# Pool engine's edge-gather loop and the SBUF scratch declared for it

A Trainium2 kernel in raw Bass, reviewed for correctness before it was run.

## The reference

~~~python
import numpy as np
import jax
import jax.numpy as jnp
def _softmax(x, axis=-1):
    return jax.nn.softmax(x, axis=axis)
def _gelu(x):
    return jax.nn.gelu(x, approximate=True)
def _silu(x):
    return jax.nn.silu(x)
def _sigmoid(x):
    return jax.nn.sigmoid(x)
def _layernorm(x, axis=-1, eps=1e-05):
    m = jnp.mean(x, axis=axis, keepdims=True)
    v = jnp.var(x, axis=axis, keepdims=True)
    return (x - m) / jnp.sqrt(v + eps)
def _scatter_add(tgt, idx, src, axis=0):
    return tgt.at[idx].add(src)
def _segment_sum(src, seg, n):
    return jax.ops.segment_sum(src, seg, n)
kernel_name = 'mk_gps_d1_gnn_r16_6e3821'
def setup_inputs(seed: int=0):
    np.random.seed(seed)
    _w = jnp.asarray
    def _rec_inputs():
        import jax
        import jax.numpy as jnp
        _gk = jax.random.key(seed)
        x = -0.000202 + 1 * jax.random.normal(jax.random.fold_in(_gk, 1), (6250, 256), jnp.float32)
        _s = jax.random.randint(jax.random.fold_in(_gk, 2), (50000,), 0, 6250, jnp.int32)
        _d = jax.random.randint(jax.random.fold_in(_gk, 3), (50000,), 0, 6250, jnp.int32)
        _loop = jnp.arange(6250, dtype=jnp.int32)
        src = jnp.concatenate([_s, _d, _loop])
        dst = jnp.concatenate([_d, _s, _loop])
        _o = jnp.argsort(dst, stable=True)
        src = src[_o]
        dst = dst[_o]
        edge_attr_64 = 0.000283511 + 1.00007 * jax.random.normal(jax.random.fold_in(_gk, 11), (106250, 64), jnp.float32)
        return (x, src, dst, edge_attr_64)
    x, src, dst, edge_attr_64 = _rec_inputs()
    def _L0_gnn_setup():
        import jax, jax.numpy as jnp
        import numpy as np
        N_NODES = 25000
        N_EDGES = 18750
        D_NODE = 256
        D_EDGE = 64
        LN_EPS = 0.001
        key = jax.random.key(seed)
        k1, k2, k3, k4 = jax.random.split(key, 4)
        node_features = jax.random.normal(k1, (N_NODES, D_NODE), dtype=jnp.float32)
        edge_index = jax.random.randint(k2, (2, N_EDGES), 0, N_NODES, dtype=jnp.int32)
        edge_features = jax.random.normal(k3, (N_EDGES, D_EDGE), dtype=jnp.float32)
        W = jax.random.normal(k4, (D_NODE + D_EDGE, D_NODE), dtype=jnp.float32) * (1.0 / np.sqrt(D_NODE + D_EDGE))
        b = jnp.zeros((D_NODE,), dtype=jnp.float32)
        gamma = jnp.ones((D_NODE,), dtype=jnp.float32)
        beta = jnp.zeros((D_NODE,), dtype=jnp.float32)
        return {'node_features': node_features, 'edge_index': edge_index, 'edge_features': edge_features, 'W': W, 'b': b, 'gamma': gamma, 'beta': beta}
    _L0_gnn_all = _L0_gnn_setup()
    _L0_gnn_in = {k: v for k, v in _L0_gnn_all.items() if k in ('W', 'b', 'gamma', 'beta')}
    del _L0_gnn_all
    def _L0_mix_setup():
        import jax, jax.numpy as jnp
        import numpy as np
        HEADS = 8
        DIM_HEAD = 64
        EPS = 1e-05
        def _inst_norm_lastdim(t):
            mu = jnp.mean(t, axis=-1, keepdims=True)
            var = jnp.mean(jnp.square(t - mu), axis=-1, keepdims=True)
            return (t - mu) * jax.lax.rsqrt(var + EPS)
        key = jax.random.key(seed)
        k1, k2, k3, k4 = jax.random.split(key, 4)
        b, n, dim = (4, 512, 256)
        inner = HEADS * DIM_HEAD
        x = jax.random.normal(k1, (b, n, dim), dtype=jnp.float32)
        Wqkv = jax.random.normal(k2, (3 * inner, dim), dtype=jnp.float32) * (1.0 / np.sqrt(dim))
        Wout = jax.random.normal(k3, (dim, inner), dtype=jnp.float32) * (1.0 / np.sqrt(inner))
        bout = jax.random.normal(k4, (dim,), dtype=jnp.float32) * 0.01
        return {'x': x, 'Wqkv': Wqkv, 'Wout': Wout, 'bout': bout}
    _L0_mix_all = _L0_mix_setup()
    _L0_mix_in = {k: v for k, v in _L0_mix_all.items() if k in ('Wqkv', 'Wout', 'bout')}
    del _L0_mix_all
    def _L0_ffn_setup():
        import jax, jax.numpy as jnp
        import numpy as np
        B, K, D = (512, 16, 256)
        E = 32
        H = int(D * 0.25)
        key = jax.random.key(seed)
        ks = jax.random.split(key, 7)
        d_rs = D ** (-0.5)
        h_rs = H ** (-0.5)
        x = jax.random.normal(ks[0], (B, K, D), dtype=jnp.float32)
        router_w = jax.random.uniform(ks[1], (E, D), jnp.float32, -d_rs, d_rs)
        router_b = jax.random.uniform(ks[2], (E,), jnp.float32, -d_rs, d_rs)
        W1 = jax.random.uniform(ks[3], (E, D, H), jnp.float32, -h_rs, h_rs)
        b1 = jax.random.uniform(ks[4], (E, H), jnp.float32, -h_rs, h_rs)
        W2 = jax.random.uniform(ks[5], (E, H, D), jnp.float32, -d_rs, d_rs)
        b2 = jax.random.uniform(ks[6], (E, D), jnp.float32, -d_rs, d_rs)
        return {'x': x, 'router_w': router_w, 'router_b': router_b, 'W1': W1, 'b1': b1, 'W2': W2, 'b2': b2}
    _L0_ffn_all = _L0_ffn_setup()
    _L0_ffn_in = {k: v for k, v in _L0_ffn_all.items() if k in ('router_w', 'router_b', 'W1', 'b1', 'W2', 'b2')}
    del _L0_ffn_all
    return {'x': x, 'src': src, 'dst': dst, 'edge_attr_64': edge_attr_64, 'L0_gnn_W': _L0_gnn_in['W'], 'L0_gnn_b': _L0_gnn_in['b'], 'L0_gnn_gamma': _L0_gnn_in['gamma'], 'L0_gnn_beta': _L0_gnn_in['beta'], 'L0_mix_Wqkv': _L0_mix_in['Wqkv'], 'L0_mix_Wout': _L0_mix_in['Wout'], 'L0_mix_bout': _L0_mix_in['bout'], 'L0_ffn_router_w': _L0_ffn_in['router_w'], 'L0_ffn_router_b': _L0_ffn_in['router_b'], 'L0_ffn_W1': _L0_ffn_in['W1'], 'L0_ffn_b1': _L0_ffn_in['b1'], 'L0_ffn_W2': _L0_ffn_in['W2'], 'L0_ffn_b2': _L0_ffn_in['b2']}
def reference(x, src, dst, edge_attr_64, L0_gnn_W, L0_gnn_b, L0_gnn_gamma, L0_gnn_beta, L0_mix_Wqkv, L0_mix_Wout, L0_mix_bout, L0_ffn_router_w, L0_ffn_router_b, L0_ffn_W1, L0_ffn_b1, L0_ffn_W2, L0_ffn_b2):
    import jax
    import jax.numpy as jnp
    def _L0_gnn_ref(node_features, edge_index, edge_features, W, b, gamma, beta):
        import jax, jax.numpy as jnp
        import numpy as np
        N_NODES = 25000
        N_EDGES = 18750
        D_NODE = 256
        D_EDGE = 64
        LN_EPS = 0.001
        source = edge_index[0]
        target = edge_index[1]
        msgs = jnp.concatenate([node_features[source], edge_features], axis=-1)
        msgs = jax.nn.silu(msgs @ W + b)
        out = jax.ops.segment_sum(msgs, target, num_segments=node_features.shape[0])
        mean = jnp.mean(out, axis=-1, keepdims=True)
        var = jnp.mean(jnp.square(out - mean), axis=-1, keepdims=True)
        out = (out - mean) * jax.lax.rsqrt(var + LN_EPS) * gamma + beta
        return out
    def _L0_mix_ref(x, Wqkv, Wout, bout):
        import jax, jax.numpy as jnp
        import numpy as np
        HEADS = 8
        DIM_HEAD = 64
        EPS = 1e-05
        def _inst_norm_lastdim(t):
            mu = jnp.mean(t, axis=-1, keepdims=True)
            var = jnp.mean(jnp.square(t - mu), axis=-1, keepdims=True)
            return (t - mu) * jax.lax.rsqrt(var + EPS)
        b, n, dim = x.shape
        qkv = jnp.einsum('bnc,fc->bnf', x, Wqkv)
        q, k, v = jnp.split(qkv, 3, axis=-1)
        def to_heads(t):
            return t.reshape(b, n, HEADS, DIM_HEAD).transpose(0, 2, 1, 3)
        q, k, v = (to_heads(q), to_heads(k), to_heads(v))
        k = _inst_norm_lastdim(k)
        v = _inst_norm_lastdim(v)
        dots = jnp.einsum('bhnd,bhne->bhde', k, v)
        out = jnp.einsum('bhnd,bhde->bhne', q, dots) / n
        out = out.transpose(0, 2, 1, 3).reshape(b, n, HEADS * DIM_HEAD)
        return jnp.einsum('bnf,cf->bnc', out, Wout) + bout
    def _L0_ffn_ref(x, router_w, router_b, W1, b1, W2, b2):
        import jax, jax.numpy as jnp
        import numpy as np
        B, K, D = (512, 16, 256)
        E = 32
        H = int(D * 0.25)
        xf = x.reshape(-1, D)
        logits = xf @ router_w.T + router_b
        idx = jnp.argmax(logits, axis=-1)
        w1t = jnp.take(W1, idx, axis=0)
        h = jnp.einsum('nd,ndh->nh', xf, w1t) + jnp.take(b1, idx, axis=0)
        h = jax.nn.relu(h)
        w2t = jnp.take(W2, idx, axis=0)
        out = jnp.einsum('nh,nhd->nd', h, w2t) + jnp.take(b2, idx, axis=0)
        out = jax.nn.relu(out)
        return out.reshape(x.shape)
    edge_index = jnp.stack([src, dst])
    xn = _layernorm(x, axis=-1)
    x = x + _L0_gnn_ref(xn, edge_index, edge_attr_64, L0_gnn_W, L0_gnn_b, L0_gnn_gamma, L0_gnn_beta) + _L0_mix_ref(xn[None], L0_mix_Wqkv, L0_mix_Wout, L0_mix_bout)[0]
    x = x + _L0_ffn_ref(_layernorm(x, axis=-1)[None], L0_ffn_router_w, L0_ffn_router_b, L0_ffn_W1, L0_ffn_b1, L0_ffn_W2, L0_ffn_b2)[0]
    return x
_drawn_inputs = setup_inputs
def setup_inputs(seed=0):
    import zlib
    import numpy as np
    out = dict(_drawn_inputs(seed))
    spreads = {'L0_gnn_b': (0.0, 0.1), 'L0_gnn_gamma': (1.0, 0.2), 'L0_gnn_beta': (0.0, 0.1)}
    factors = {'L0_mix_bout': 5.808, 'L0_ffn_b1': 8.0, 'L0_ffn_b2': 3.477}
    for name, (base, spread) in spreads.items():
        noise = np.random.default_rng([zlib.crc32(name.encode()), seed]).standard_normal(out[name].shape)
        drawn = base * np.exp(spread * noise) if base else spread * noise
        out[name] = jnp.asarray(drawn.astype(out[name].dtype))
    for name, factor in factors.items():
        out[name] = (out[name] * factor).astype(out[name].dtype)
    return out
~~~

## The kernel before

This version passed the check below.

Parts that the change does not touch are left out, as marked.

~~~python
from contextlib import ExitStack
import numpy as np
import concourse.bass as bass
from concourse import mybir
ALU = mybir.AluOpType
ACT = mybir.ActivationFunctionType
AX = mybir.AxisListType
F32 = mybir.dt.float32
F32R = mybir.dt.float32r
I32 = mybir.dt.int32
P = 128
N_NODES = 6250
D = 256
KC = D // P
N_EDGES = 106250
D_EDGE = 64
NT = -(-N_NODES // P)
X_LOADS = [(0, 2), (2, 7)] + [(t, t + 7) for t in range(7, NT, 7)]
assert X_LOADS[-1][1] == NT
STORE = 4
STORES = -(-NT // STORE)
XT_PARTS, Y_PARTS = 3, 3
WINDOW = 32
GROUPS = P // WINDOW
QUADS = 3
PAIR = GROUPS // 2
TILES = GROUPS * QUADS
GROUP_EDGES = QUADS * P
SUPER_EDGES = GROUPS * GROUP_EDGES
NS = 2 * -(-N_EDGES // (2 * SUPER_EDGES))
NI = NS // 2
LAST_GROUPS = -(-(N_EDGES - (NS - 1) * SUPER_EDGES) // GROUP_EDGES)
assert 0 < LAST_GROUPS <= GROUPS
NC = NS * QUADS
RING_CHUNKS = 10
RAW_CHUNKS = 5
RAW = RAW_CHUNKS * GROUPS
RAW_GROUP = 8
A_TILES = NT + RAW
RAW_LOADS = [(t, min(t + RAW_GROUP, A_TILES)) for t in range(NT, A_TILES, RAW_GROUP)]
A_LOADS = X_LOADS + RAW_LOADS
RAW_STATS = 40
SS_LAG = 2
KV = 3
KV_UNITS = 2 * NT
KV_AT = 4
CB = 3
CN = NT // CB
C_LAST = NT - CB * (CN - 1)
C_FIRST = NI - CN
STEPS = 2 * QUADS
HEADS = 8
DH = 64
INNER = HEADS * DH
PAIRS = INNER // P
EXPERTS = 32
HID = 64
MEAN, RSTD, NODE = D, D + 1, D + 2
ROW = D + 4
PACK = KC * HID + D + 1
PICK = KC * HID + D
SLOT_TILES = (NT * P + EXPERTS * (P - 1)) // P
PAD_DST = 1 << 20
NO_NODE = 1 << 20
LN_EPS = 1e-5
GNN_EPS = 1e-3
HEAD_EPS = LN_EPS
def program(nc, x, attr, src, dst, base_group, base_row, w_gnn, b_gnn, gamma, beta, wq, wk_t, wv_t,
            wout_t, bout, router_t, router_b, experts, out):
    with ExitStack() as ctx:
        def sb(name, shape, dt=F32):
            return ctx.enter_context(nc.sbuf_tensor(name, shape, dt))
        def sem(name):
            return ctx.enter_context(nc.semaphore(name))
        y_dram = nc.dram_tensor("y_dram", [NT * P, D], F32).ap()
        xt_dram = nc.dram_tensor("xt_dram", [NT, P, D], F32).ap()
        sorted_in = nc.dram_tensor("sorted_in", [SLOT_TILES * P, ROW], F32).ap()
# ... lines 78 to 81 left out
        banks = ctx.enter_context(nc.psum_tensor("banks", [P, 8, 512], F32))
# ... lines 83 to 139 left out
        N_CONSTS = 9
# ... lines 141 to 237 left out
        S = Semaphores()
# ... lines 239 to 242 left out
        EMPTIED = 5
        EMPTIES = SLOT_TILES // EMPTIED
        assert SLOT_TILES == EMPTIED * EMPTIES
        packs = acc.rearrange("p t d -> p (t d)")[:, 0:EXPERTS * PICK].rearrange("p (e n) -> p e n", n=PICK)
        AT_ONCE = 8
        PACK_LOADS = 3 * (EXPERTS // AT_ONCE)
        BLOCKS = P // EXPERTS
# ... lines 250 to 461 left out
            dve.wait_ge(S.bases_summed, k + 1)
            dve.tensor_copy(c_buf.bases[:, :], bases_region).then_inc(S.bases_read, 1)
            dve.wait_ge(S.bases_read, k + 1)
            dve.wait_ge(S.new_made, k + 1)
            dve.tensor_tensor(c_buf.step[:, :], c_buf.bases[0:EXPERTS, 0:1], c_buf.pages[:, 0:1], ALU.subtract).then_inc(S.step_made, 1)
            dve.wait_ge(S.step_made, k * 2 + 1)
            dve.tensor_tensor(c_buf.step[:, :], c_buf.step[:, :], c_buf.old[:, :], ALU.subtract).then_inc(S.step_made, 1)
            dve.wait_ge(S.step_made, k * 2 + 2)
            if later(k):
                dve.wait_ge(S.offsets_summed, k)
            for c, value in enumerate((c_buf.pages[:, 0:1], c_buf.step[:, :], c_buf.old[:, :])):
                ins = dve.tensor_scalar(c_buf.spread[:, c, :], ident[0:EXPERTS, 0:EXPERTS], value, None, ALU.mult)
            ins.then_inc(S.spread_made, 1)
            dve.scalar_tensor_tensor(out=c_buf.grown[:, :], in0=c_buf.new[:, :], scalar=0.0, in1=c_buf.step[:, :], op0=ALU.is_gt, op1=ALU.mult)
            dve.scalar_tensor_tensor(out=c_buf.owner_work[:, :], in0=c_buf.page_iota[:, :], scalar=c_buf.bases[:, 1:2], in1=owner[:, :],
                                     op0=ALU.is_ge, op1=ALU.subtract)
            dve.wait_ge(S.spread_made, k + 1)
            dve.tensor_copy(c_buf.pages[:, :], c_buf.pages_after[:, 0:1].to_broadcast([EXPERTS, 2])).then_inc(S.paged, 1)
            dve.wait_ge(S.paged, k * 2 + 1)
            dve.tensor_tensor(c_buf.old[:, :], c_buf.old[:, :], c_buf.grown[:, :], ALU.add)
            dve.scalar_tensor_tensor(out=owner[:, :], in0=c_buf.page_iota[:, :], scalar=c_buf.bases[:, 0:1], in1=c_buf.owner_work[:, :],
                                     op0=ALU.is_ge, op1=ALU.subtract).then_inc(S.paged, 1)
            dve.wait_ge(S.paged, k * 2 + 2)
        def c_slots(dve, n, k, m=CB):
            def link(ins, i):
                ins.then_inc(S.slot_steps, 1)
                dve.wait_ge(S.slot_steps, k * 5 + i)
            wide = [P, m, EXPERTS]
            work, ranks = c_buf.work[:, 0:m, :], c_buf.ranks[:, 0:m, :]
            dve.wait_ge(S.offsets_summed, k + 1)
            dve.tensor_scalar(c_buf.offsets[:, :, :], offsets_region.rearrange("p (c e) -> p c e", c=3), float(P), None, ALU.mult).then_inc(S.offsets_read, 1)
            dve.wait_ge(S.offsets_read, k + 1)
            dve.wait_ge(S.ranks_read, k + 1)
            link(dve.tensor_tensor(work, ranks, c_buf.offsets[:, 0:1, :].to_broadcast(wide), ALU.is_ge), 1)
            link(dve.tensor_tensor(work, work, c_buf.offsets[:, 1:2, :].to_broadcast(wide), ALU.mult), 2)
            link(dve.tensor_tensor(work, work, c_buf.offsets[:, 2:3, :].to_broadcast(wide), ALU.add), 3)
            link(dve.tensor_tensor(work, work, ranks, ALU.add), 4)
            dve.tensor_tensor(work, work, onehot[:, bass.ds(n * CB, m), :], ALU.mult).then_inc(S.slot_steps, 1)
            dve.wait_ge(S.slot_steps, k * 5 + 5)
            dve.tensor_reduce(c_buf.slot_f[:, 0:m], work, AX.X, ALU.add).then_inc(S.slots_made, 1)
            dve.wait_ge(S.slots_made, k * 2 + 1)
            dve.tensor_copy(slot_i[:, bass.ds(n * CB, m)], c_buf.slot_f[:, 0:m]).then_inc(S.slots_made, 1)
        CLEARS = 4
        def c_clear(dve, done):
            dve.memset(owner[:, :], 0.0).then_inc(done, 1)
            dve.memset(c_buf.pages[:, :], 0.0).then_inc(done, 1)
            dve.memset(c_buf.old[:, :], 0.0).then_inc(done, 1)
            dve.tensor_scalar(c_buf.counted[:, :], reversed_iota[:, :], 0.0, None, ALU.mult).then_inc(done, 1)
        def c_pe(pe, n, k, m=CB):
            pe.wait_ge(S.offsets_read, k)
            c_mix(pe, n, k, list(part_of(1, m)) + [0, 1], m)
            c_turn(pe, k, m)
            c_logits(pe, k, m)
            c_count(pe, n, k, m)
            c_after(pe, k)
            c_bases(pe, k)
            c_spread(pe, k)
        def c_act(act, k, m=CB):
            c_root(act, k, 0, m)
            c_root(act, k, 1, m)
            for part in range(2):
                c_copy(act, k, part, m)
        def c_dve(dve, n, k, m=CB):
            c_rows_bias(dve, k, m)
            c_moments(dve, n, k, 0, m)
            c_centre(dve, n, k, m)
            c_sum(dve, n, k, m)
            c_moments(dve, n, k, 1, m)
            c_norm(dve, n, k, m)
            c_choose(dve, n, k, m)
            c_pages(dve, k)
            c_ranks(dve, n, k, m)
            c_offsets(dve, k)
            c_slots(dve, n, k, m)
        with ExitStack() as ctx_b:
            def sb_b(name, shape, dt=F32):
                return ctx_b.enter_context(nc.sbuf_tensor(name, shape, dt))
            w_edge = sb_b("w_edge", [P, D])
            attr_sb = sb_b("attr_sb", [P, 2, QUADS, PAIR, P])
            msg = sb_b("msg", [P, RING_CHUNKS, GROUPS, D])
            ring = msg.rearrange("p c g d -> p (c g d)")
            Y_RING, XN_RING, XT_RING = 12, 4, 12
            WARM_UP = 8
            assert RAW_CHUNKS * GROUPS + Y_RING <= RING_CHUNKS * GROUPS
            y = ring[:, RAW * D:(RAW + Y_RING) * D].rearrange("p (t d) -> p t d", d=D)
            xn = node_work[:, 0:XN_RING, :]
            xt = node_work[:, XN_RING:XN_RING + XT_RING, :]
            mask = sb_b("mask", [P, 2, TILES, WINDOW])
            place_mask = sb_b("place_mask", [P, 2, 2 * P])
            window = sb_b("window", [P, 2, D])
            w_node = place_mask
            b_rows = window[:, 0, :]
            mask_space = mask.rearrange("p h t w -> p (h t w)")
            stats = mask_space[:, 0:A_TILES * 6].rearrange("p (t f) -> p t f", f=6)
            moments = mask_space[:, A_TILES * 6:A_TILES * 8].rearrange("p (t f) -> p t f", f=2)
            rstd = mask_space[:, A_TILES * 8:A_TILES * 9]
            shift = mask_space[:, A_TILES * 9:A_TILES * 10]
            RAW_AT = NT + 1 - RAW
            raw_landed = [sem(f"raw_landed{i}") for i in range(len(RAW_LOADS))]
            def stats_at(i, t):
                lo, hi = A_LOADS[i]
                return max(0, lo - 8 + (t - lo) // 2) if t < NT else RAW_STATS + (t - NT) // 2
            def average_at(i):
                lo, hi = A_LOADS[i]
                return max(0, lo - 5) if lo < NT else stats_at(i, hi - 1)
            def scale_at(i):
                lo, hi = A_LOADS[i]
                return lo - 3 if lo < NT else average_at(i) + 2
            def x_of(t):
                return x_all[:, t, :] if t < NT else acc[:, RAW_AT + t - NT, :]
            def gathers_of(n):
                if n < RAW_CHUNKS:
                    return 0
                return GROUPS if n < NC - QUADS else LAST_GROUPS
            head_var = sb_b("head_var", [P, 2 * HEADS])
            kv_scale = sb_b("kv_scale", [P, HEADS])
            wkv_mean = sb_b("wkv_mean", [P, KC * 2 * HEADS])
            b_steps = sem("b_steps")
            w_edge_landed = sem("w_edge_landed")
            attr_landed = [sem(f"attr_landed{h}") for h in range(2)]
            kv_xt_landed = [sem(f"kv_xt_landed{r}") for r in range(KV)]
            gathered = [sem(f"gathered{c}") for c in range(RING_CHUNKS)]
            edge_summed = sem("edge_summed")
            msg_added = sem("msg_added")
            silu_done = sem("silu_done")
            segments_summed = sem("segments_summed")
            mask_made = sem("mask_made")
            place_made = sem("place_made")
            window_copied = sem("window_copied")
            placed = sem("placed")
            acc_added = sem("acc_added")
            centred_weights = sem("centred_weights")
            kv_multiplied = sem("kv_multiplied")
            kv_copied = sem("kv_copied")
            squared = sem("squared")
            var_summed = sem("var_summed")
            heads_rooted = sem("heads_rooted")
            heads_inverted = sem("heads_inverted")
            scale_made = sem("scale_made")
            v_scaled = sem("v_scaled")
            dots_done = sem("dots_done")
            dots_masked = sem("dots_masked")
            dots_out_summed = sem("dots_out_summed")
            dots_out_copied = sem("dots_out_copied")
            w_mix_summed = sem("w_mix_summed")
            w_mix_made = sem("w_mix_made")
            c_ready = sem("c_ready")
            miss_found = sem("miss_found")
            miss_known = sem("miss_known")
            MASK_DOTS = KV_UNITS + KV_AT + 5
            MIX_DOTS = MASK_DOTS + 2
            MIX_WEIGHTS = MIX_DOTS + 2
            FIND_MISSED = C_FIRST * STEPS
            assert MIX_WEIGHTS + 1 < FIND_MISSED
            def batch_at(n, after):
                n -= (C_FIRST + 1) * STEPS + after
                return n // STEPS if n % STEPS == 0 and 0 <= n // STEPS < CN - 1 else None
            def supertile_at(n, after):
                return (n - after) // QUADS if (n - after) % QUADS == 0 and 0 <= (n - after) // QUADS < NS else None
            PLACE, COPY_WINDOW, ADD_BLOCK = 5, 4, 6
            RING = 16
            HALF = RING // 2
            LOAD = 4
            PICKED = 4
            ITERS = SLOT_TILES // RING
            assert SLOT_TILES == ITERS * RING
            MAIN = ITERS - 1
            tile_expert = sb_b("tile_expert", [P, SLOT_TILES], I32)
            reused = 0
            def in_ring(shape):
                nonlocal reused
                begin, reused = reused, reused + int(np.prod(shape))
                assert reused <= RING_CHUNKS * GROUPS * D
                names = "abc"[:len(shape)]
                return ring[:, begin:reused].rearrange(f"p ({' '.join(names)}) -> p {' '.join(names)}", **dict(zip(names[1:], shape[1:])))
            slot_rows = in_ring([RING, ROW])
            weights = in_ring([PICKED, 2, PICK])
            node = sb_b("node", [P, HALF], I32)
            assert C_LAST == 4
            slot_xf = c_buf.xf.rearrange("p (q a) d -> p q a d", a=2)
            slot_xt = c_buf.xf_t.rearrange("p (q a) d -> p q a d", a=2)
            hidden_t = in_ring([2, P])
            result = in_ring([HALF, D])
            chosen_pairs = sb_b("chosen_pairs", [P, SLOT_TILES // 2])
            spare = onehot.rearrange("p t e -> p (t e)")
            chosen_rows = spare[:, 0:PICKED * P].rearrange("p (q e) -> p q e", e=P)
            b2_split = spare[:, PICKED * P:PICKED * P + D]
            b1_pairs = sb_b("b1_pairs", [P, SLOT_TILES // 2])
            more_f = sb_b("more_f", [P, 1])
            more_i = sb_b("more_i", [P, 1], I32)
            d_steps = sem("d_steps")
            pages_summed = sem("pages_summed")
            experts_known = sem("experts_known")
            biases_made = sem("biases_made")
            chosen_spread = sem("chosen_spread")
            b1_summed = sem("b1_summed")
            b1_made = sem("b1_made")
            rows_landed = [sem(f"rows_landed{part}") for part in range(RING // LOAD)]
            result_stored = [sem(f"result_stored{q}") for q in range(HALF // 2)]
            weights_picked = sem("weights_picked")
            slots_normed = sem("slots_normed")
            slots_turned = sem("slots_turned")
            slots_t_made = sem("slots_t_made")
            hidden_summed = sem("hidden_summed")
            hidden_t_made = sem("hidden_t_made")
            result_summed = sem("result_summed")
            result_made = sem("result_made")
            def run_sync(sp, begin, end, done=0):
                def load(i, part, first=False):
                    if not first:
                        sp.wait_ge(result_made, (i + done) * HALF + (part + 1) * LOAD // 2 - HALF)
                    sp.dma_start(slot_rows[:, part * LOAD:(part + 1) * LOAD, :],
                                 slot_tiles[:, bass.ds(i * RING + part * LOAD, LOAD), :]).then_inc(rows_landed[part], 16)
                for part in range(RING // LOAD):
                    load(begin, part, first=(begin + done == 0))
                if begin + 1 < end:
                    with sp.Fori(begin + 1, end) as i:
                        for part in range(RING // LOAD):
                            load(i, part)
            def run_pool(pool, begin, end, done=0):
                with pool.Fori(begin, end) as i:
                    for c in range(RING):
                        if c % 2 == 0:
                            pool.wait_ge(result_made, (i + done) * HALF + c // 2 + 1)
                            pool.sem_inc(tick, 1)
                        pool.indirect_dma_start(out, bass.IndirectOffsetOnAxis(ap=node[:, c % HALF:c % HALF + 1], axis=0), result[:, c % HALF, :], None,
                                                bounds_check=NT * P - 1, oob_is_err=False).then_inc(result_stored[c % HALF // 2], 16)
                for q in range(HALF // 2):
                    pool.wait_ge(result_stored[q], 2 * 2 * 16 * (end + done))
            def run_tensor(pe, begin, end, done=0):
                def turn(i, q, first=False):
# ... lines 693 to 778 left out
            def run_vector(dve, begin, end, done=0):
# ... lines 780 to 803 left out
                LAG = 3
# ... lines 805 to 872 left out
            with nc.Block(no_gpsimd_drain=True) as block:
# ... lines 874 to 889 left out
                        sp.wait_ge(xt_made, hi)
                        sp.dma_start(xt_tiles[:, lo:hi, :], xt[:, lo % XT_RING:lo % XT_RING + hi - lo, :]).then_inc(xt_stored[m % XT_PARTS], 16)
                    def store_y(m):
                        lo, hi = m * STORE, min(m * STORE + STORE, NT)
                        sp.wait_ge(y_made, hi)
                        sp.dma_start(y_tiles[:, lo:hi, :], y[:, lo % Y_RING:lo % Y_RING + hi - lo, :]).then_inc(y_stored[m % Y_PARTS], 16)
                    sp.dma_start(w_node[:, :, :], w_gnn[0:D, :].rearrange("(k p) n -> p k n", p=P)).then_inc(first_landed, 16)
                    sp.dma_start(b_rows[:, :], b_gnn.to_broadcast([P, D])).then_inc(first_landed, 16)
                    for m in range(STORES - 2):
                        store_xt(m)
                        store_y(m)
                        if m == STORES // 2:
                            for a in range(2):
                                sp.dma_start(w_edge[a * D_EDGE:(a + 1) * D_EDGE, :], w_gnn[D:D + D_EDGE, :]).then_inc(w_edge_landed, 16)
                            load(0)
                    store_xt(STORES - 2)
                    store_y(STORES - 2)
                    store_y(STORES - 1)
                    store_xt(STORES - 1)
                    sp.wait_ge(xn_made, NT)
                    for part in range(Y_PARTS):
                        sp.wait_ge(y_stored[part], 16 * stores_of(part, Y_PARTS))
                    load(1)
                    sp.dma_start(wkv[:, :, 0:INNER], wv_t.rearrange("(k p) n -> p k n", p=P)).then_inc(consts_landed, 16)
                    sp.dma_start(wkv[:, :, INNER:2 * INNER], wk_t.rearrange("(k p) n -> p k n", p=P)).then_inc(consts_landed, 16)
                    sp.dma_start(wq_sb[:, :, :], wq.rearrange("(k p) n -> p k n", p=P)).then_inc(consts_landed, 16)
                    sp.dma_start(wo_sb[:, :, :], wout_t.rearrange("(k p) n -> p k n", p=P)).then_inc(consts_landed, 16)
                    sp.dma_start(gamma_rows[:, :], gamma.to_broadcast([P, D])).then_inc(consts_landed, 16)
                    sp.dma_start(rb_rows[:, :], router_b.to_broadcast([P, EXPERTS])).then_inc(consts_landed, 16)
                    sp.dma_start(router[:, :, :], router_t.rearrange("(k p) n -> p k n", p=P)).then_inc(consts_landed, 16)
                    sp.dma_start(beta_rows[:, :], beta.to_broadcast([P, D])).then_inc(consts_landed, 16)
                    sp.dma_start(bout_rows[:, :], bout.to_broadcast([P, D])).then_inc(consts_landed, 16)
                    for part in range(XT_PARTS):
                        sp.wait_ge(xt_stored[part], 16 * stores_of(part, XT_PARTS))
                    for t in range(KV):
                        load_kv(t)
                    for n in range(NC):
                        s = supertile_at(n, -5)
                        if s is not None and s >= 2:
                            load(s)
                        if n >= KV_AT and n % 2 == 0 and KV <= (n - KV_AT) // 2 + 2 < NT:
                            load_kv((n - KV_AT) // 2 + 2)
                        if n == 0:
                            sp.wait_ge(zeroed, 2)
                        if n % STEPS == 5 and n // STEPS < EMPTIES:
                            empty_slots(sp, n // STEPS)
                        if n == FIND_MISSED:
                            c_load(sp, 0, 0)
                            c_load_rows(sp, 0, 0)
                            load_biases(sp)
                        b = batch_at(n, 2)
                        if b is not None:
                            c_load(sp, b + 1, b + 1, CB if b + 1 < CN - 1 else C_LAST)
                        b = batch_at(n, 5)
                        if b is not None:
                            c_load_rows(sp, b + 1, b + 1, CB if b + 1 < CN - 1 else C_LAST)
                    sp.wait_ge(S.centred, CN)
                    load_packs(sp)
                    begin_sync(sp, 0)
                    run_sync(sp, 0, MAIN)
                @block.gpsimd
                def _(pool):
                    def gather(n):
                        c = n % RING_CHUNKS
                        if n >= RING_CHUNKS:
                            pool.wait_ge(segments_summed, n + 1 - RING_CHUNKS)
                        for g in range(gathers_of(n)):
                            pool.indirect_dma_start(
                                msg[:, c, g, :], None, y_dram,
                                bass.IndirectOffsetOnAxis(ap=src_i[:, n * GROUPS + g:n * GROUPS + g + 1], axis=0)).then_inc(gathered[c], 16)
                    def gather_raw(r):
                        pool.indirect_dma_start(
                            x_of(NT + r), None, x,
                            bass.IndirectOffsetOnAxis(ap=src_i[:, r:r + 1], axis=0)).then_inc(raw_landed[r // RAW_GROUP], 16)
                    def load_x(i):
                        lo, hi = X_LOADS[i]
                        if i >= 2:
                            pool.wait_ge(x_landed[i % 2], 16 * (i // 2))
                        pool.dma_start(x_all[:, lo:hi, :], x_tiles[:, lo:hi, :]).then_inc(x_landed[i % 2], 16)
                    load_x(0)
                    load_x(1)
                    pool.memset(ident[:, :], 0.0).then_inc(pool_consts, 1)
                    pool.memset(tri[:, :], 1.0).then_inc(pool_consts, 1)
                    pool.memset(ones[:, :], 1.0).then_inc(consts_made, 1)
                    pool.memset(eps[:, 0:1], LN_EPS).then_inc(consts_made, 1)
                    pool.memset(eps[:, 1:2], GNN_EPS).then_inc(consts_made, 1)
                    pool.wait_ge(pool_consts, 2)
                    pool.affine_select(out=ident[:, :], in_=ident[:, :], compare_op=ALU.not_equal, fill=1.0, base=0,
                                       pattern=[[-1, P]], channel_multiplier=1).then_inc(consts_made, 1)
                    pool.affine_select(out=tri[:, :], in_=tri[:, :], compare_op=ALU.is_gt, fill=0.0, base=0,
                                       pattern=[[1, P]], channel_multiplier=-1).then_inc(consts_made, 1)
                    pool.iota(iota_i[:, :], [[1, D]], base=0, channel_multiplier=0).then_inc(consts_made, 1)
                    pool.iota(row_i[:, :], [[0, 1]], base=0, channel_multiplier=1).then_inc(consts_made, 1)
                    load_x(2)
                    pool.memset(empty_row[:, :], 0.0).then_inc(zeroed, 1)
                    pool.wait_ge(zeroed, 1)
                    pool.memset(empty_row[:, NODE:NODE + 1], float(NO_NODE)).then_inc(zeroed, 1)
                    pool.iota(tile_iota_i[:, :], [[1, SLOT_TILES]], base=0, channel_multiplier=0).then_inc(acc_cleared, 1)
                    pool.iota(node_i[:, :], [[P, NT]], base=0, channel_multiplier=1).then_inc(acc_cleared, 1)
                    load_x(3)
                    pool.dma_start(src_i[:, :], src).then_inc(src_landed, 16)
                    for i in range(4, len(X_LOADS)):
                        load_x(i)
                    pool.dma_start(dst_i[:, :], dst).then_inc(edges_landed, 16)
                    pool.dma_start(base_i[:, :], base_group.to_broadcast([P, NS * GROUPS])).then_inc(edges_landed, 16)
                    for g in range(GROUPS):
                        pool.dma_start(base_row_i[g * WINDOW:(g + 1) * WINDOW, :],
                                       base_row[g:g + 1, :].to_broadcast([WINDOW, NS])).then_inc(edges_landed, 16)
                    pool.wait_ge(src_landed, 16)
                    for r in range(RAW):
                        gather_raw(r)
                    for part in range(Y_PARTS):
                        pool.wait_ge(y_stored[part], 16 * stores_of(part, Y_PARTS))
                    for n in range(RAW_CHUNKS, NC):
                        gather(n)
                    pool.wait_ge(slots_emptied, 16 * EMPTIES)
                    for t in range(NT):
                        if t % CB == 0 and t // CB < CN:
                            pool.wait_ge(S.slots_made, 2 * (t // CB + 1))
                        scatter_rows(pool, t)
                    run_pool(pool, 0, MAIN)
                @block.tensor
                def _(pe):
                    def edge_products(n):
                        s, k = divmod(n, QUADS)
                        if k == 0:
                            pe.wait_ge(attr_landed[s % 2], (s // 2 + 1) * 32)
                        if n >= 1:
                            pe.wait_ge(msg_added, n)
                        for g in range(PAIR):
                            for a in range(2):
                                rows = slice(a * D_EDGE, (a + 1) * D_EDGE)
                                ins = pe.matmul(banks[:, a, g * D:(g + 1) * D], attr_sb[rows, s % 2, k, g, :],
                                                w_edge[rows, :], start=True, stop=True)
                        ins.then_inc(edge_summed, 1)
                    def segment_sums(n):
                        s, k = divmod(n, QUADS)
                        pe.wait_ge(silu_done, n + 1)
                        if k == 0:
                            pe.wait_ge(mask_made, s + 1)
                            if s >= 2:
                                pe.wait_ge(acc_added, s - 1)
                        for g in range(GROUPS):
                            ins = pe.matmul(banks[g * WINDOW:(g + 1) * WINDOW, 4 + s % 2, 0:D], mask[:, s % 2, k * GROUPS + g, :],
                                            msg[:, n % RING_CHUNKS, g, :], start=(k == 0), stop=(k == QUADS - 1))
                        ins.then_inc(segments_summed, 1)
                    def place_windows(s):
                        pe.wait_ge(window_copied, s + 1)
                        pe.wait_ge(place_made, s + 1)
                        for b in range(2):
                            ins = pe.matmul(banks[:, 4 + s % 2, b * D:(b + 1) * D], place_mask[:, s % 2, b * P:(b + 1) * P],
                                            window[:, s % 2, :], start=True, stop=True)
                        ins.then_inc(placed, 1)
                    def keys_values(u):
                        t, part = divmod(u, 2)
                        if part == 0:
                            pe.wait_ge(kv_xt_landed[t % KV], (t // KV + 1) * 16)
                        if u == 0:
                            pe.wait_ge(consts_landed, 16 * N_CONSTS)
                            pe.wait_ge(centred_weights, KC)
                        if u >= 2:
                            pe.wait_ge(kv_copied, u - 1)
                        for k in range(KC):
                            ins = pe.matmul(banks[:, 2 + u % 2, :], kv_xt[:, t % KV, k * P:(k + 1) * P],
                                            wkv[:, k, part * INNER:(part + 1) * INNER], start=(k == 0), stop=(k == KC - 1))
                        ins.then_inc(kv_multiplied, 1)
                    def dots(t):
                        pe.wait_ge(v_scaled, t + 1)
                        for h in range(HEADS):
                            lanes = slice(h % 2 * DH, (h % 2 + 1) * DH)
                            head = slice(h * DH, (h + 1) * DH)
                            ins = pe.matmul(banks[lanes, 7, head], scaled_v[:, t % KV, head], kv[:, t % KV, INNER + h * DH:INNER + (h + 1) * DH],
                                            start=(t == 0 and h < 2), stop=True, skip_group_check=True)
                        ins.then_inc(dots_done, 1)
                    def mix_dots():
                        pe.wait_ge(dots_masked, 1)
                        for q in range(PAIRS):
                            ins = pe.matmul(banks[:, 6 + q // 2, (q % 2) * D:(q % 2 + 1) * D], dots_blocks[:, q, :], wo_sb[:, q, :],
                                            start=True, stop=True)
                        ins.then_inc(dots_out_summed, 1)
                    def mix_weights():
                        pe.wait_ge(dots_out_copied, 1)
                        for k in range(KC):
                            for q in range(PAIRS):
                                ins = pe.matmul(banks[:, 6, k * D:(k + 1) * D], wq_sb[:, q, k * P:(k + 1) * P], dots_out[:, q, :],
                                                start=(q == 0), stop=(q == PAIRS - 1))
                        ins.then_inc(w_mix_summed, 1)
                    def turn(j):
                        pe.wait_ge(xn_made, j + 1)
                        if j >= 2:
                            pe.wait_ge(xt_made, j - 1)
                        for k in range(KC):
                            ins = pe.transpose(banks[:, j % 2, k * P:(k + 1) * P], xn[:, j % XN_RING, k * P:(k + 1) * P], ident[:, :])
                        ins.then_inc(turned, 1)
                    def multiply(j):
                        pe.wait_ge(xt_made, j + 1)
                        if j >= 4:
                            pe.wait_ge(y_made, j - 3)
                        for k in range(KC):
                            ins = pe.matmul(banks[:, 2 + j % 4, 0:D], xt[:, j % XT_RING, k * P:(k + 1) * P], w_node[:, k, :],
                                            start=(k == 0), stop=(k == KC - 1))
                        ins.then_inc(y_summed, 1)
                    pe.wait_ge(consts_made, 4)
                    for _ in range(WARM_UP):
                        pe.matmul(banks[:, 6, 0:P], ident[:, :], ident[:, :], start=True, stop=True)
                    pe.wait_ge(consts_made, 7)
                    turn(0)
                    pe.wait_ge(first_landed, 16 * 2)
                    for j in range(A_TILES):
                        if j + 1 < A_TILES:
                            turn(j + 1)
                        multiply(j)
                    pe.wait_ge(w_edge_landed, 32)
                    pe.wait_ge(y_made, A_TILES)
                    edge_products(0)
                    for n in range(NC):
                        if n + 1 < NC:
                            edge_products(n + 1)
                        if n >= SS_LAG:
                            segment_sums(n - SS_LAG)
                        s = supertile_at(n, PLACE)
                        if s is not None:
                            place_windows(s)
                        u = n - KV_AT
                        if 0 <= u < KV_UNITS:
                            keys_values(u)
                        if u >= 5 and u % 2 == 1 and (u - 5) // 2 < NT:
                            dots((u - 5) // 2)
                        if n == MIX_DOTS:
                            mix_dots()
                        if n == MIX_WEIGHTS:
# ... lines 1121 to 1194 left out
                def _(dve):
# ... lines 1196 to 1322 left out
                    CLEARED = 12
# ... lines 1324 to 1595 left out
            any_missed = nc.values_load(miss_i[0:1, 0:1], min_val=0, max_val=1)
            index_g = sb_b("index_g", [P, 1], I32)
            wanted = sb_b("wanted", [P, 1])
            reused = 0
            attr_g = in_ring([P])[0:D_EDGE, :]
# ... lines 1601 to 1741 left out
def _layout(inputs):
# ... lines 1743 to 1746 left out
    E = NS * SUPER_EDGES
# ... lines 1748 to 1778 left out
def kernel(**inputs):
# ... lines 1780 to 1783 left out
    for name, a in _layout(inputs).items():
        arrays[f"in_{name}"] = a
        args[name] = nc.dram_tensor(f"in_{name}", a.shape, mybir.dt.from_np(a.dtype), kind="ExternalInput").ap()
    args["out"] = nc.dram_tensor("out_0", (NT * P, D), F32, kind="ExternalOutput").ap()
# ... lines 1788 to 1791 left out
~~~

## The change

The Pool queue issues the indirect gathers of node rows for the edge chunks. This version gives Pool one small compute instruction after each chunk's gathers, a memset of a one-column scratch tensor. Nothing consumes the scratch, so the data flow, the semaphores and the results of the message-passing phase should stay as they were. Only the rhythm of the Pool queue changes.

~~~diff
--- before.py
+++ after.py
@@ -573,8 +573,9 @@
                 if n < RAW_CHUNKS:
                     return 0
                 return GROUPS if n < NC - QUADS else LAST_GROUPS
             head_var = sb_b("head_var", [P, 2 * HEADS])
+            unread = sb_b("unread", [P, 1])
             kv_scale = sb_b("kv_scale", [P, HEADS])
             wkv_mean = sb_b("wkv_mean", [P, KC * 2 * HEADS])
             b_steps = sem("b_steps")
             w_edge_landed = sem("w_edge_landed")
@@ -1001,8 +1002,9 @@
                     for part in range(Y_PARTS):
                         pool.wait_ge(y_stored[part], 16 * stores_of(part, Y_PARTS))
                     for n in range(RAW_CHUNKS, NC):
                         gather(n)
+                        pool.memset(unread[:, :], 0.0)
                     pool.wait_ge(slots_emptied, 16 * EMPTIES)
                     for t in range(NT):
                         if t % CB == 0 and t // CB < CN:
                             pool.wait_ge(S.slots_made, 2 * (t // CB + 1))
~~~

## The check

The check is the build for the chip, then a run in the instruction-level simulator with its race detector on. The run must end, and the outputs must be finite and agree with the reference within bounds. The ways it can end:

A. it passes
B. a data race: two accesses to the same memory (SBUF, PSUM or DRAM) that nothing orders, a PSUM bank conflict among them
C. a semaphore race: a wait that different increments can meet, or an increment or clear that is not ordered with a wait and can change what the wait sees
D. deadlock or hang: instructions wait on each other for ever, whether the build finds the cycle, the simulator stops, or the run times out
E. NaN or inf turns up in an output or on the way
F. wrong values: finite, but they differ from the reference by more than the check allows
G. a read of memory that was never written or still holds another tile's data, or an access out of bounds
H. the build refuses the kernel: no space, an operand or instruction that the hardware rules do not allow, or a check of the builder such as low-precision accumulation
I. the chip stops the program with an error

## The review, before the run

**What is new.** There is one SBUF tensor, `unread = sb_b("unread", [P, 1])`, and one instruction, `pool.memset(unread[:, :], 0.0)`. It runs after `gather(n)` for n in `range(RAW_CHUNKS, NC)`. NS = 70 and NC = 210, so there are 205 memsets, all on the same four bytes of each partition. None has a `then_inc`.

**Writers and readers of `unread`.** Pool is the only writer and there is no reader. An uninitialised read or a wrong value cannot come from it. The only possible conflict is each memset against the one before it.

**What orders memset n before memset n+1.** Between them are the four indirect DMAs of `gather(n + 1)` and, for n + 1 >= 10, `pool.wait_ge(segments_summed, n + 1 - RING_CHUNKS)` evaluated at the new n.
- For n = 5 to 9 there is no wait at all, so those five memsets are separated only by DMA issues.
- From n = 10 the wait is for `segments_summed >= n - 9`. It proves that chunk n - 10 was consumed. At best this reaches back to a Pool instruction about ten chunks old, never to memset n - 1.
- The DMA increments on `gathered[c]` signal that the gathered rows landed. Pool does not wait on them here, and they do not signal that a memset completed.

Consecutive memsets are therefore ordered by queue position alone. On silicon this is probably harmless. The Trainium skill's GPSIMD Engine Reference says each Q7 core handles its own 16 partitions of every instruction, so the same core writes the same bytes again, with the same zero. The same page also says that Pool's program order is not a completion barrier.

**How the passing code treats this case.** It guards same-engine hazards on Pool and DVE:
- `pool.memset(empty_row[:, :], 0.0).then_inc(zeroed, 1)` is followed by `pool.wait_ge(zeroed, 1)` before `pool.memset(empty_row[:, NODE:NODE + 1], ...)`. That is a plain Pool write-after-write.
- The DVE waits on `S.spread_made` before it overwrites `c_buf.pages`, which its own preceding instructions read.
- One visible unguarded repeat write is the `WARM_UP` matmuls into `banks[:, 6, 0:P]`. That is on PE, so it does not show that Pool is excused.

If the detector wants the earlier access complete before the later one starts, the memsets at n = 5 and n = 6 are the first unordered pair. This place deserves the least trust.

**Semaphores.** No increment or wait was added, so every count on `gathered`, `segments_summed`, `slots_emptied` and the rest is unchanged. No deadlock path is added, because a memset waits for nothing.

**Gather ring.** `msg[:, c, g, :]` is still rewritten only after `segments_summed`. The memset touches no part of `msg`, `y_dram` or `src_i`.

**Engine rules.** The memset is fp32 in SBUF on all partitions from partition 0, a form Pool already uses for `eps`. PSUM is not involved.

**Space.** The addition is four bytes per partition plus any alignment. The kernel packs SBUF hard: `stats` lives in the mask space, `packs` in `acc`, and the later buffers in `ring`. The declarations with visible sizes do not prove that there is slack. Several tiny tensors such as `more_f` and `wanted` are allocated the same way, so exhaustion over one column is unlikely.

**Timing.** Pool gains 205 short instructions. The Trainium skill's SBUF page says Pool can block behind some DVE instructions on the shared port. That costs time but cannot create a cycle.

**Numerics.** These are untouched.

Chances: A 33%, B 58%, C 1%, D 1%, E 0.5%, F 1%, G 1%, H 4%, I 0.5%.

Forecast: B

## The result

The version failed with a data race.

~~~text
RaceCondition: Single-core race (core 0)
WRITE(unread) without proper synchronization with prior op WRITE(unread) which is Pool instruction #58, but this WRITE is only synchronized with Pool instructions through #18.
Prior Instruction I-693 :  PL Memset out=[dt.float32@unread_set:[[1, 128], [1, 1]]] mode=Const constant=0 
Current Instruction I-706 :  PL Memset out=[dt.float32@unread_set:[[1, 128], [1, 1]]] mode=Const constant=0 
~~~

## The repair

A later version passed the same check. Against the failing version:

~~~diff
--- before.py
+++ after.py
@@ -572,18 +572,19 @@
             def gathers_of(n):
                 if n < RAW_CHUNKS:
                     return 0
                 return GROUPS if n < NC - QUADS else LAST_GROUPS
             head_var = sb_b("head_var", [P, 2 * HEADS])
             unread = sb_b("unread", [P, 1])
             kv_scale = sb_b("kv_scale", [P, HEADS])
             wkv_mean = sb_b("wkv_mean", [P, KC * 2 * HEADS])
             b_steps = sem("b_steps")
+            cell_written = sem("cell_written")
             w_edge_landed = sem("w_edge_landed")
             attr_landed = [sem(f"attr_landed{h}") for h in range(2)]
             kv_xt_landed = [sem(f"kv_xt_landed{r}") for r in range(KV)]
             gathered = [sem(f"gathered{c}") for c in range(RING_CHUNKS)]
             edge_summed = sem("edge_summed")
             msg_added = sem("msg_added")
             silu_done = sem("silu_done")
             segments_summed = sem("segments_summed")
             mask_made = sem("mask_made")
@@ -997,19 +998,21 @@
                         pool.dma_start(base_row_i[g * WINDOW:(g + 1) * WINDOW, :],
                                        base_row[g:g + 1, :].to_broadcast([WINDOW, NS])).then_inc(edges_landed, 16)
                     pool.wait_ge(src_landed, 16)
                     for r in range(RAW):
                         gather_raw(r)
                     for part in range(Y_PARTS):
                         pool.wait_ge(y_stored[part], 16 * stores_of(part, Y_PARTS))
                     for n in range(RAW_CHUNKS, NC):
                         gather(n)
-                        pool.memset(unread[:, :], 0.0)
+                        if n > RAW_CHUNKS:
+                            pool.wait_ge(cell_written, n - RAW_CHUNKS)
+                        pool.memset(unread[:, :], 0.0).then_inc(cell_written, 1)
                     pool.wait_ge(slots_emptied, 16 * EMPTIES)
                     for t in range(NT):
                         if t % CB == 0 and t // CB < CN:
                             pool.wait_ge(S.slots_made, 2 * (t // CB + 1))
                         scatter_rows(pool, t)
                     run_pool(pool, 0, MAIN)
                 @block.tensor
                 def _(pe):
                     def edge_products(n):
~~~

## Which parts matter

Each of these was run through the same check:

- only the part of the repair at lines 581 to 581 (from `w_edge_landed = sem("w_edge_landed")`) of the failing version: failed with a data race, as before

## Why

**The fault.** The loop `for n in range(RAW_CHUNKS, NC):` runs from 5 to 209, because NS is 70 and NC is 210. On each of its 205 trips it executes `pool.memset(unread[:, :], 0.0)`. Every trip writes the same four bytes of each partition. The memset carries no `then_inc`, so nothing can wait directly for its completion.

**What stands between two memsets.** From one memset to the next, Pool executes only `gather(n)` of the next trip. For n = 5 to 9, `gather` has no wait, because `if n >= RING_CHUNKS:` is false. From n = 10 it waits for `segments_summed` to reach n − 9, which tells of chunk n − 10. That says nothing about the memset of trip n − 1.

The gathers raise `gathered[c]` when rows land, but Pool does not wait on that semaphore in this loop. The second memset therefore starts with no proof that the first has finished.

**How the message arises.** The tool reports a WRITE of `unread` against a prior WRITE of `unread`, and both instructions are `PL Memset`. It says that the prior one is Pool instruction #58, while the current one is synchronized with Pool only through #18. So the detector did not count queue order on Pool as completion here. The repair shows that a completion increment and a semaphore wait on it did satisfy it.

The waits that Pool has passed before the loop (`pool_consts`, `zeroed`, the landed loads, `y_stored`) can prove only earlier work. By the code, trips 5 and 6 already form an unordered pair. Which trips the report names is not counted out here, since parts of the program are left out.

**The repair.** Two changes together build the missing edge:
- `.then_inc(cell_written, 1)` makes each memset signal its own completion.
- `pool.wait_ge(cell_written, n - RAW_CHUNKS)`, guarded by `if n > RAW_CHUNKS:`, makes each later memset wait.

At trip n exactly n − 5 memsets have been issued, so the wait demands all of them: 1 at n = 6, and 204 at n = 209. The guard skips trip 5, which has no predecessor. The only increments shown on `cell_written` are these memsets, and all those a wait counts come earlier in the same queue, so no cycle arises.

The line `cell_written = sem("cell_written")` only declares the semaphore. Run alone, it left the same kind of failure, as it adds neither an increment nor a wait. The increment without the wait was not run, and neither was the wait without the increment.

This cures the ordering rather than hiding it from the detector: the second write now really follows the completion of the first. Since nothing reads `unread`, removing the memset would also do. The version without it is the one that passed before the change.

**Not settled.** The runs do not show how the detector numbers Pool instructions, or which event proved instructions through #18. They also do not show whether some sparser set of waits would satisfy it.

## On a chip

Only the checker objects, as far as the evidence goes: every write stores the same 0.0 and nothing reads `unread`. The Trainium skill's GPSIMD Engine Reference supports this, since each Q7 core serves its own 16 partitions and starts its share of the next instruction after finishing its share of the last. No chip run is shown.

## The review in hindsight

The forecast and the cause were both right. The step that decided it was the search for an ordering event between consecutive memsets, closing with "Consecutive memsets are therefore ordered by queue position alone."

The review then looked at how the passing code treats a plain Pool write after write. It found `pool.wait_ge(zeroed, 1)` between the two memsets of `empty_row`, which pointed to a detector that wants completion. It also set aside the `WARM_UP` matmuls correctly, as a different engine.

One small slip: it says that "the four indirect DMAs of `gather(n + 1)`" separate the memsets. For n = 207 to 209, `gathers_of` returns `LAST_GROUPS`, which is 1. This does not affect the argument.

## What to carry to other kernels

When a compute instruction on Pool or DVE is added inside a loop, treat its own previous trip as a conflicting access, even if the target is scratch that nothing reads and the value never changes. Issue order on one Pool queue did not satisfy this race detector; a completion increment on the write and a wait before the next one did. Check that any wait already in the loop reaches the immediately preceding trip, and not only one many trips back. Declaring a semaphore orders nothing until an increment and a wait use it.
